# A change to a kernel

A Trainium2 kernel in raw Bass. Each change is traced through the code before it is run; then its result is given, and at the end why.

## The inputs

The reference program's inputs, by name, type and shape:

~~~text
L0_attn_x: float32 [8, 512, 128]
L0_attn_Wq: float32 [128, 128]
L0_attn_bq: float32 [128]
L0_attn_Wk: float32 [128, 128]
L0_attn_bk: float32 [128]
L0_attn_Wv: float32 [128, 128]
L0_attn_bv: float32 [128]
L0_attn_Wo: float32 [128, 128]
L0_attn_bo: float32 [128]
L0_ffn_W1: float32 [512, 128]
L0_ffn_b1: float32 [512]
L0_ffn_W2: float32 [128, 512]
L0_ffn_b2: float32 [128]
~~~

## The kernel

This version passes the check below. Parts that the changes do not touch are left out, as marked.

~~~python
import itertools
from contextlib import ExitStack
import numpy as np
import concourse.bass as bass
from concourse import mybir
ALU = mybir.AluOpType
ACT = mybir.ActivationFunctionType
AX_X = mybir.AxisListType.X
F32 = mybir.dt.float32
F32R = mybir.dt.float32r
F16 = mybir.dt.float16
BF16 = mybir.dt.bfloat16
P = 128
B, S, D = 8, 512, 128
H = 16
DH = D // H
F = 512
T = S // P
FT = F // P
QUAD = 4
NQ = H // QUAD
NPAIR = H // 2
PARTS = 2
PROD = PARTS * PARTS * DH
TILE_ROWS = 64
ROWS_EXP = TILE_ROWS
ROWS_MAX = ROWS_EXP - PARTS
STEPS = NPAIR * T
# ... lines 29 to 35 stand in the diff
ODD = 16
LN_EPS = 1e-5
Q_EPS = 1e-5
SCALE = float(DH) ** -0.5
STACK_LANDED = 16 * 4
ROWS_FILLED = 16 * 2
ROPE_STEPS = 5
SPLIT_STEPS = 2
FIRST_CONST_DMAS = 4
# ... lines 45 to 56 stand in the diff
    "e m out_T", "e m ffn1_stats@5 ffn1_up1", "e m", "e ffn1_up2 pv m", "e m ffn1_up3 pv max_T2", "e m", "e out m",
    "e m ffn1_down0", "e m ffn1_down1 attn_stats ffn2_stats", "e m", "e ffn1_down2 ffn1_down3 pv m", "e pv m",
    "e m max_T3 pv heads_copy0 ffn2_T", "e pv heads_T0 m", "e m ffn2_up0 pv ffn2_up1", "e m", "e v m", "e pv ffn2_up2 m",
# ... lines 60 to 70 left out
def work(b, n):
    found = []
    for word in PLANS[b][n].split():
        name, _, ahead = word.partition("@")
        name, part = (name[:-1], int(name[-1])) if name[-1].isdigit() else (name, 0)
        j = b + (int(ahead) if ahead else AHEAD.get(name.split("_")[0], 0))
# ... lines 77 to 83 stand in the diff
def first_ffn(part, j, banks):
    count = {"T": 1, "up": FT, "down": T}[part]
# ... lines 86 to 105 stand in the diff
END_FILL_SPLIT = 8
END_FILL_HIDDEN = 6
# ... lines 108 to 111 left out
        for use in work(*divmod(n, STEPS)):
# ... lines 113 to 118 left out
PLACE = {what: place for place, what in enumerate(SCORE_ORDER)}
def wait(engine, semaphore, value):
    if value > 0:
        engine.wait_ge(semaphore, value)
def macaron_layer(nc, x, w_qk, b_qk, wv, bv, wo, bo, w1, b1, w2, b2, ident, rope_cos, rope_sin, out):
    with ExitStack() as ctx:
        def sb(name, shape, dt=F32):
            return ctx.enter_context(nc.sbuf_tensor(name, shape, dt))
        def psum(name, shape, dt=F32):
            return ctx.enter_context(nc.psum_tensor(name, shape, dt))
        def sem(name):
            return ctx.enter_context(nc.semaphore(name))
        resid = sb("resid", [P, B * T, D])
        probs = sb("probs", [P, RING, QUAD, S])
        q_stack = sb("q_stack", [P, 2, NPAIR, S], F32R)
        k_stack = sb("k_stack", [P, 2, NPAIR, S], F32R)
# ... lines 135 to 140 left out
        w_proj = sb("w_proj", [P, 6, D])
        b1_col = sb("b1_col", [P, FT])
        bqk_col = sb("bqk_col", [P, 4])
# ... lines 144 to 146 left out
        ident_f = sb("ident_f", [P, P])
        ones_f = sb("ones_f", [P, P])
        cos_t = sb("cos_t", [P, S])
        sin_t = sb("sin_t", [P, S])
# ... lines 151 to 153 left out
        normed = {n: sb(f"normed_{n}", [P, T, D]) for n in ("ffn1", "attn", "ffn2")}
        stats = {n: sb(f"stats_{n}", [P, T, 6]) for n in normed}
        mean_var = {n: sb(f"mean_var_{n}", [P, T, 2]) for n in normed}
        var_eps = {n: sb(f"var_eps_{n}", [P, T]) for n in normed}
        rstd = {n: sb(f"rstd_{n}", [P, T]) for n in normed}
        xb = {n: sb(f"xb_{n}", [P, T, D]) for n in ("ffn1", "out", "ffn2")}
# ... lines 160 to 162 left out
        x_T = sb("x_T", [P, S])
        qk = {n: sb(f"{n}_32", [P, S]) for n in "qk"}
        qk_swap = {n: sb(f"{n}_swap", [P, S]) for n in "qk"}
        qk_parts = {n: sb(f"{n}_parts", [P, PARTS, S], F32R) for n in "qk"}
        rope_a = {n: sb(f"rope_a_{n}", [P, S]) for n in "qk"}
        rope_b = {n: sb(f"rope_b_{n}", [P, S]) for n in "qk"}
# ... lines 169 to 176 stand in the diff
        attn_out = sb("attn_out", [P, T, 2, NPAIR * DH])
        attn_T = sb("attn_T", [P, S])
        unit = psum("unit", [P, UNITS, 2, S])
        heads_acc = psum("heads_acc", [P, S])
        side = psum("side", [P, S])
        scratch = {n: nc.dram_tensor(f"{n}_scratch", [2, PARTS, PARTS, P, S], F32, kind="Internal").ap() for n in "qk"}
        s_x = [sem(f"x_landed_{j}") for j in range(B)]
        s_ident = sem("ident_landed")
# ... lines 185 to 187 left out
        s_const = sem("q_k_rope_consts_landed")
        s_late = sem("v_out_consts_landed")
# ... lines 190 to 192 left out
        s_rows_fill = [sem(f"stack_rows_filled_{k}") for k in ("even", "odd")]
        s_zeros = {n: sem(f"{n}_stack_slots_set_to_zero") for n in "qk"}
        s_v_fill = sem("v_heads_filled_with_constants")
# ... lines 196 to 202 left out
        s_stats = {n: sem(f"stats_done_{n}") for n in normed}
        s_var = {n: sem(f"var_ready_{n}") for n in normed}
        s_vareps = {n: sem(f"var_eps_ready_{n}") for n in normed}
        s_rstd = {n: sem(f"rstd_ready_{n}") for n in normed}
        s_normed = {n: sem(f"normed_{n}_ready") for n in normed}
        s_xb = {n: sem(f"xb_{n}_ready") for n in xb}
        s_T = {n: sem(f"normed_T_{n}_in_psum") for n in normed}
        s_hi = {n: sem(f"x_hi_{n}_ready") for n in ("ffn1", "ffn2")}
        s_lo = {n: sem(f"x_lo_{n}_ready") for n in ("ffn1", "ffn2")}
        s_up = {n: sem(f"up_{n}_in_psum") for n in ("ffn1", "ffn2")}
        s_hid = {n: sem(f"hidden_{n}_ready") for n in ("ffn1", "ffn2")}
        s_down = {n: sem(f"down_{n}_in_psum") for n in ("ffn1", "ffn2")}
        s_x1 = sem("x1_ready")
# ... lines 216 to 218 left out
        s_qk_psum = {n: sem(f"{n}_in_psum") for n in "qk"}
        s_qk = {n: sem(f"{n}_32_ready") for n in "qk"}
        s_swap = {n: sem(f"{n}_swap_landed") for n in "qk"}
        s_rope = {n: sem(f"{n}_rope_steps") for n in "qk"}
        s_first_psum = sem("first_q_k_projections_in_psum")
        s_first_rope = {n: sem(f"{n}_first_rope_steps") for n in "qk"}
        s_first_hi = {n: sem(f"{n}_first_hi_ready") for n in "qk"}
        s_first_lo = {n: sem(f"{n}_first_lo_ready") for n in "qk"}
        s_scratch = {n: sem(f"{n}_scratch_landed") for n in "qk"}
        s_stack_first = [sem(f"first_quads_landed_{k}") for k in ("even", "odd")]
        s_stack = [sem(f"stack_landed_{k}") for k in ("even", "odd")]
        s_v_psum = sem("v_in_psum")
        s_v = sem("v_heads_filled")
# ... lines 232 to 241 stand in the diff
        s_scoresT = sem("scores_T_in_psum")
        s_exp = sem("probs_ready")
# ... lines 244 to 273 left out
        def bank_of(b):
            if b == HEADS_BANK:
                return heads_acc[:]
            return side[:] if b == 0 else unit[:, UNITS - 1 - (b - 1) // 2, (b - 1) % 2, :]
        def tokens_of(b):
            return bank_of(b).rearrange("p (t d) -> p t d", t=T)
        def unit_of(use):
            return unit[:, use % UNITS, :, :]
        def unit_free(use):
            if use < UNITS:
                return None
            what, n = SCORE_ORDER[use - UNITS]
            return (s_max if what == "max" else s_exp), n + 1
# ... lines 287 to 294 stand in the diff
                return s_qk[name], index
            if name in ("q_first", "k_first"):
                return s_first_rope[name[0]], arg + 1
            if name in ("ffn1_up", "ffn2_up"):
                return s_hid[name[:4]], index * FT + (arg + 1)
            if name in ("ffn1_T", "ffn2_T"):
                return s_lo[name[:4]], index + 1
# ... lines 302 to 308 stand in the diff
        def end_up_bank(h, f):
            return bank_of(1 + 2 * h + f // 2)[:, f % 2 * (S // 2):(f % 2 + 1) * (S // 2)]
# ... lines 311 to 313 left out
        def ln_apply(engine, n, j):
            engine.wait_ge(s_rstd[n], j + 1)
            wait(engine, s_T[n], j)
            for t in range(T):
                engine.tensor_scalar(normed[n][:, t, :], resid[:, j * T + t, :], mean_var[n][:, t, 0:1],
                                     rstd[n][:, t:t + 1], ALU.subtract, ALU.mult).then_inc(s_normed[n], 1)
        def rotate_begin(engine, n, j):
# ... lines 321 to 327 stand in the diff
            done = (j - 1) * ROPE_STEPS
            engine.wait_ge(s_swap[n], j * 32)
            engine.tensor_tensor(rope_b[n][:], qk_swap[n][:], sin_t[:], ALU.mult).then_inc(s_rope[n], 1)
            engine.wait_ge(s_rope[n], done + 2)
            engine.tensor_tensor(rope_a[n][:], rope_a[n][:], rope_b[n][:], ALU.add).then_inc(s_rope[n], 1)
        def rope_parts(engine, n, j):
# ... lines 334 to 339 stand in the diff
                                 ALU.subtract).then_inc(s_rope[n], 1)
        def part_to_scratch(engine, n, j, c):
            to = scratch[n][j % 2, c, :, :, :] if n == "q" else scratch[n][j % 2, :, c, :, :]
            part = qk_parts[n][:, c, :].bitcast(F32).unsqueeze(1).to_broadcast([P, PARTS, S])
            engine.dma_start(to.rearrange("c p t -> p c t"), part).then_inc(s_scratch[n], 16)
        def rows_to_stack(engine, n, j, e, hs, landed):
            tile = q_stack if n == "q" else k_stack
            products = scratch[n][j % 2].rearrange("q k (d e h) t -> (q k d) e (h t)", d=DH, e=2)
            engine.dma_start(tile[64 * e:64 * e + PROD, j % 2, hs, :].bitcast(F32).rearrange("p h t -> p (h t)"),
                             products[:, e, hs.start * S:hs.stop * S]).then_inc(landed, 16)
        @block.sync
        def _(sp):
# ... lines 352 to 364 left out
            for n, w in enumerate((wv, wo)):
                sp.dma_start(w_proj[:, 4 + n, :], w).then_inc(s_late, 16)
            load_x(2)
            for j in range(3, B):
# ... lines 369 to 386 stand in the diff
                    part_to_scratch(sp, n, j, c)
            def stack(j, hs, landed):
                for n in "qk":
                    sp.wait_ge(s_scratch[n], (j + 1) * 16 * PARTS)
                if j == 1:
                    sp.wait_ge(s_zeros["q"], 2)
                wait(sp, s_scoresT, (j - 1) * STEPS)
                for e in range(2):
                    for n in "kq":
                        rows_to_stack(sp, n, j, e, hs, landed)
            def max_row(quad):
                g = quad % NQ
                sp.wait_ge(s_maxT, quad)
# ... lines 400 to 420 stand in the diff
                    max_row(1)
                    swap("q", 1)
                if on("values", b):
                    to_scratch("k", b + 1)
                if 0 < b < B:
                    max_row(b * NQ + 1)
# ... lines 427 to 451 left out
        def _(pe):
            def scores_of(k):
                if k >= ALL_STEPS:
                    return
# ... lines 456 to 465 stand in the diff
                for e in range(2):
                    part = slice(64 * e, 64 * e + ROWS_MAX)
                    mm = pe.matmul(to[:, e, :], q_stack[part, quad // NQ % 2, pair, t * P:(t + 1) * P],
                                   k_stack[part, quad // NQ % 2, pair, :],
                                   start=True, stop=True)
                mm.then_inc(s_scores, 1)
            def scores_T_of(n):
                quad, r = divmod(n, QSTEPS)
                pair = (quad % NQ) * 2 + r % 2
                kt = r // 2
# ... lines 476 to 482 stand in the diff
                to = unit_of(PLACE["exp", n])
                for e in range(2):
                    part = slice(64 * e, 64 * e + ROWS_EXP)
# ... lines 486 to 489 left out
            def values(burst):
                quad, kt = divmod(burst, T)
                b, g = divmod(quad, NQ)
# ... lines 493 to 499 stand in the diff
                for j in range(QUAD):
                    at = (kt * 2 + half) * QUAD + j
# ... lines 502 to 505 left out
            def side_work(use):
# ... lines 507 to 511 left out
                if held[b] is not None and not (name.endswith("_down") and arg):
                    pe.wait_ge(*bank_taken(*held[b]))
# ... lines 514 to 524 stand in the diff
                elif name == "heads_T":
                    pe.wait_ge(s_heads, index * 2 + arg + 1)
# ... lines 527 to 529 left out
                elif name == "out_T":
                    pe.wait_ge(s_attn, (index + 1) * 2)
                    for t in range(T):
# ... lines 533 to 548 stand in the diff
                    for t in range(T):
                        mm = pe.matmul(to[:, t * P:(t + 1) * P], lhs[:, t * P:(t + 1) * P], w_proj[:, w, :],
# ... lines 551 to 557 left out
                elif name.endswith("_down"):
                    if arg == 0:
                        pe.wait_ge(s_hid[which], (index + 1) * FT)
                    for n in range(FT):
                        mm = pe.matmul(to[:, arg * P:(arg + 1) * P], hidden[:, n, arg * P:(arg + 1) * P],
# ... lines 563 to 568 stand in the diff
                    pe.matmul(heads_acc[:, 0:2 * P], some[:, 0:P], some, start=True, stop=True)
            pe.wait_ge(s_ones, 1)
# ... lines 571 to 575 left out
            for use in PROLOGUE:
                if use[:3] == ("ffn1_up", 0, 0):
                    pe.wait_ge(s_wq, 1)
                if use[:3] == ("ffn1_down", 0, 0):
# ... lines 580 to 606 stand in the diff
                for use in work(*divmod(n, STEPS)):
                    if use[0] == "e":
                        scores_T_of(n)
                    elif use[0] == "m":
                        scores_of(next(maxima))
# ... lines 612 to 620 stand in the diff
                values(last_burst)
            pe.wait_ge(*bank_taken(*held[0]))
# ... lines 623 to 665 left out
        def _(act):
            def side_part(use):
                if use is None:
                    return
# ... lines 670 to 679 stand in the diff
                elif name == "attn_T":
                    act.wait_ge(s_T["attn"], index + 1)
                    act.activation(x_T[:], of, ACT.Copy).then_inc(s_xT, 1)
                elif name in ("ffn1_T", "ffn2_T"):
                    act.wait_ge(s_T[which], index + 1)
                    act.activation(x_hi[:], of, ACT.Copy).then_inc(s_hi[which], 1)
                elif name in ("q", "k"):
                    act.wait_ge(s_qk_psum[name], index)
                    wait(act, s_rope[name], (index - 1) * ROPE_STEPS)
                    n = "qk".index(name)
                    act.activation(qk[name][:], of, ACT.Identity, bias=bqk_col[:, n:n + 1]).then_inc(s_qk[name], 1)
                elif name.endswith("_up"):
                    act.wait_ge(s_up[which], index * FT + (arg + 1))
                    act.activation(hidden[:, arg, :], of, ACT.Relu, bias=b1_col[:, arg:arg + 1]).then_inc(s_hid[which], 1)
                elif name == "out_T":
                    act.wait_ge(s_outT_psum, index + 1)
                    act.activation(attn_T[:], of, ACT.Copy).then_inc(s_outT, 1)
            def exps(n):
# ... lines 698 to 701 left out
                act.activation(probs[:, burst % RING, 2 * pp:2 * pp + 2, :], unit_of(PLACE["exp", n]), ACT.Exp,
                               scale=SCALE).then_inc(s_exp, 1)
            def take_heads(half):
# ... lines 705 to 714 stand in the diff
            act.activation(hidden[:, 0, :], w1_raw[:], ACT.Abs, accum_out=abs_sum[:, 0:1]).then_inc(s_abs, 1)
            act.wait_ge(s_w2, 16)
            act.activation(hidden[:, 1, :], w2_raw[:].rearrange("p n d -> p (n d)"), ACT.Abs,
# ... lines 718 to 756 stand in the diff
            act.wait_ge(s_headsT, B * 2 - 1)
            for h, cols in enumerate(end_columns):
                act.activation(heads[:, cols], heads_acc[:, cols], ACT.Copy).then_inc(s_end_heads, 1)
# ... lines 760 to 774 left out
        def _(dve):
            def ln_stats(n, j):
                if n == "ffn1":
                    dve.wait_ge(s_x[j], 16)
                else:
                    dve.wait_ge(s_x1 if n == "attn" else s_x2, j + 1)
                for t in range(T):
                    dve.bn_stats(stats[n][:, t, :], resid[:, j * T + t, :]).then_inc(s_stats[n], 1)
                dve.wait_ge(s_stats[n], (j + 1) * T)
                wait(dve, s_normed[n], j * T)
                for t in range(T):
                    dve.bn_aggr(mean_var[n][:, t, :], stats[n][:, t, :]).then_inc(s_var[n], 1)
# ... lines 787 to 796 stand in the diff
                whole = maxima[:, quad % 2, :, :]
                dve.tensor_scalar(max_parts[:, :, 0, :], whole, 1.0, 0.0, ALU.mult, ALU.add).then_inc(s_split, 1)
# ... lines 799 to 815 left out
            def side_part(use):
# ... lines 817 to 841 left out
                elif name.endswith("_down") and arg == T - 1:
                    dve.wait_ge(s_down[which], index + 1)
                    dve.wait_ge(s_xb[which], index + 1)
                    dve.tensor_tensor(batch_rows(index), tokens_of(b), xb[which][:], ALU.add)\
                       .then_inc(s_x1 if which == "ffn1" else s_y, 1)
# ... lines 847 to 852 stand in the diff
            dve.tensor_scalar(thr[:, 0, :], side[:, 0:2], 1.0 / (F * D), Q_EPS, ALU.mult, ALU.add).then_inc(s_thr, 1)
# ... lines 854 to 870 left out
            dve.tensor_scalar(b2_half[:], rows[:, 2:3, :], 0.5, None, ALU.mult).then_inc(s_b2h, 1)
            ln_apply(dve, "ffn1", 1)
# ... lines 873 to 914 stand in the diff
                    else:
                        side_part(use)
# ... lines 917 to 959 left out
        def _(pool):
# ... lines 961 to 977 left out
            pool.wait_ge(s_v_fill, 1)
            pool.memset(v_heads[:].rearrange("p b h w -> p (b h) w")[:, :, DH:WIN:2 * ODD], 1.0).then_inc(s_v_fill, 1)
# ... lines 980 to 990 stand in the diff
            ln_rstd("ffn1", 3)
            ln_apply(pool, "ffn1", 3)
# ... lines 993 to 1069 left out
~~~

## The check

Each version is built for the chip and then run in the instruction-level simulator with its race detector on. The run must end, and the outputs must be finite and agree with the reference within bounds. A version can fail by a data race, a semaphore race, a deadlock, NaN or inf, wrong values, a read of memory that it has not written, or a refusal by the build. The simulator fills memory that was never written with NaN and refuses most reads of bytes that still belong to an earlier tile.

## Change 1, to the kernel above

~~~diff
--- before.py
+++ after.py
@@ -29,7 +29,7 @@
 QSTEPS = 2 * T
 ALL_STEPS = B * STEPS
 ALL_QUADS = B * NQ
-OPEN_MAX = 8
+OPEN_MAX = 6
 RING = 4
 UNITS = 3
 WIN = 48
@@ -45,12 +45,13 @@
 LATE_CONST_DMAS = 4
 AHEAD = {"ffn1": 4, "attn": 2, "k": 2, "q": 2, "v": 1, "out": -1, "ffn2": -1}
 FIRST = [
-    "e m fill1", "e m first_max_T1", "e m m fill2 attn_T@1", "e m m fill2 k@1", "e m m q@1", "e m m ffn1_T@3",
-    "e m pv m max_T1", "e m pv m ffn1_up0@3", "e m pv ffn1_up1@3", "e m pv ffn1_up2@3", "e m ffn1_up3@3",
-    "e m pv max_T2 ffn1_stats", "e m ffn1_down0@3 ffn1_down1@3", "e pv m ffn1_down2@3 ffn1_down3@3 ", "e m", "e pv m v",
-    "e m attn_stats ffn1_T", "e m pv", "e m heads_copy0 ffn1_up0", "e m max_T3 ffn1_stats@5", "e pv m ffn1_up1",
-    "e m heads_T0 pv", "e m ffn1_up2 ffn1_up3", "e m pv ffn1_down0", "e m ffn1_down1 ffn1_down2 ffn1_down3", "e m pv",
-    "e m max_T4", "e pv m attn_T", "e m k", "e pv m", "e m q", "e m pv",
+    "e m ffn1_T@2", "e m", "e m ffn1_up0@2 attn_stats@1", "e m ffn1_up1@2 first_rows1", "e m m ffn1_up2@2",
+    "e m m ffn1_up3@2 ffn1_stats@3", "e m pv m ffn1_down0@2 ffn1_down1@2", "e m pv m ffn1_down2@2 ffn1_down3@2 attn_T@1",
+    "e m pv m max_T1 k@1", "e m pv ffn1_T@3 m", "e m q@1 m", "e m pv m ffn1_up0@3", "e m max_T2 ffn1_stats ffn1_up1@3",
+    "e pv m ffn1_up2@3", "e m ffn1_up3@3", "e pv m v", "e m attn_stats ffn1_down0@3 ffn1_down1@3", "e m pv",
+    "e m heads_copy0 ffn1_down2@3 ffn1_down3@3 ", "e m max_T3 ffn1_stats@5 ffn1_T", "e pv m ffn1_up0",
+    "e m heads_T0 pv ffn1_up1", "e m ffn1_up2 ffn1_up3", "e m pv ffn1_down0", "e m ffn1_down1 ffn1_down2 ffn1_down3",
+    "e m pv", "e m max_T4", "e pv m attn_T", "e m k", "e pv m", "e m q", "e m pv",
 ]
 STEADY = [
     "e m ffn1_T", "e m", "e pv m heads_copy1@-1 ffn1_up0", "e m pv max_T1", "e m", "e heads_T1@-1 pv m", "e m pv",
@@ -77,7 +78,7 @@
         if name == "max_T":
             part, j = 0, b * NQ + part
         if 0 <= j < (ALL_QUADS if name == "max_T" else B):
-            found.append((name, part, j, HEADS_BANK if name == "first_max_T" else 0))
+            found.append((name, part, j, 0))
     return found
 def on(kind, b):
     return {"ffn1": b + 4 < B, "proj": b + 2 < B, "values": b + 1 < B, "post": b > 0}[kind]
@@ -86,20 +87,24 @@
     return [(f"ffn1_{part}", t, j, banks[t % len(banks)]) for t in range(count)]
 PROLOGUE = (first_ffn("T", 0, [0]) + first_ffn("up", 0, [1, 2, 3, 4]) + first_ffn("down", 0, [5])
             + first_ffn("T", 1, [0]) + first_ffn("up", 1, [1, 2, 3, 4])
-            + [("attn_T", 0, 0, 0), ("k_first", 0, 0, 5), ("k_first", 1, 0, 6), ("q_first", 0, 0, 1), ("q_first", 1, 0, 2),
-               ("v", 0, 0, 3)]
-            + first_ffn("down", 1, [4]) + first_ffn("T", 2, [0]) + first_ffn("up", 2, [1, 2, 3, 0]))
+            + [("attn_T", 0, 0, 0), ("k_first", 0, 0, 5), ("k_first", 1, 0, 6)])
+HALF = S // 2
+Q_HALVES = [(part, half, 1 + part) for half in range(2) for part in range(2)]
 SIDE_BANKS = 7
 HEADS_BANK = SIDE_BANKS
-BESIDE_MAX = dict(zip((0, 1, 2, 3), first_ffn("down", 2, [0])))
-BESIDE_MAX_TAKEN = 7
-FIRST_MAX_T = {6: 0}
+WHOLE, FIRST_HALF, SECOND_HALF = slice(0, S), slice(0, HALF), slice(HALF, S)
+SPREAD = [("k", 0, WHOLE, 3), ("q", 0, FIRST_HALF, HEADS_BANK), ("k", 1, WHOLE, 4), ("q", 0, SECOND_HALF, 0),
+          ("q", 1, WHOLE, HEADS_BANK)]
+SPREAD_SET = 2 * 2 * PARTS + 1
+SPREAD_OF_HEADS, SPREAD_OF_SIDE = 2, 4
+MAX_NEEDS = [2, 3, 4, 4, 5, 5, 5, 5]
+OPENING_DOWN = ("ffn1_down", 0, 1, 0)
+OPENING = [("v", 0, 0, 0), ("fill", 4), ("spread", 0), ("spread", 1), ("spread", 2), ("max", 0), ("spread", 3), ("max", 1),
+           ("spread", 4), ("max", 2), ("ffn1_down", 0, 1, 0), ("max", 3), ("ffn1_down", 1, 1, 0), ("max", 4),
+           ("rows_spread", 0), ("max", 5), ("ffn1_down", 2, 1, 0), ("rows_max", 0), ("ffn1_down", 3, 1, 0)]
+BESIDE_MAX_TAKEN = 5
 FILL = {("ffn1_up", 0, 0): 8, ("k_first", 0, 0): 6}
 FILL_FIRST = 20
-FILL_BEFORE_MAX = 10
-FILL_BETWEEN_MAX = 4
-FILL_BEFORE_EXP = 14
-FILL_BESIDE_EXP = 4
 END_FILL_HEADS = 4
 END_FILL_OUT = 4
 END_FILL_NORM = 24
@@ -169,8 +174,11 @@
         minus_rows = sb("minus_rows", [PARTS, S])
         maxima = sb("maxima", [P, 2, 2, QSTEPS])
         max_parts = sb("max_parts", [P, 2, PARTS, QSTEPS], F32R)
-        first_parts = sb("first_parts", [P, 2, 2, PARTS, T], F32R)
-        first_max_T = [sb(f"first_max_T_{p}", [2 * PARTS * T, P]) for p in range(2)]
+        spread = sb("spread", [P, 2, 2, PARTS, P], F32R)
+        ident_r = sb("ident_r", [P, P], F32R)
+        minus_col = sb("minus_col", [P, 1])
+        minus_parts = sb("minus_parts", [P, 2, PARTS])
+        max_cols = sb("max_cols", [P, T, P], F32R)
         max_T = sb("max_T", [2 * PARTS * QSTEPS, P])
         heads = sb("heads", [P, S])
         sums_inv = sb("sums_inv", [P, T, NPAIR])
@@ -232,10 +240,16 @@
         s_scores = sem("scores_in_psum")
         s_max = sem("maxima_done")
         s_split = sem("max_split_steps")
+        s_blank = sem("spread_and_max_cols_set_to_zero")
+        s_spread = sem("spread_patterns_set")
+        s_minus = sem("minus_col_steps")
+        s_spread_psum = sem("first_operands_spread_in_psum")
+        s_first_stack = sem("first_operands_in_stack")
         s_first_split = sem("first_max_split_steps")
-        s_first_maxT_psum = sem("first_max_T_in_psum")
-        s_first_maxT = sem("first_max_T_ready")
-        s_first_maxrow = [sem(f"first_max_rows_landed_{p}") for p in range(2)]
+        s_first_rows_psum = sem("first_max_rows_in_psum")
+        s_first_rows = sem("first_max_rows_in_stack")
+        s_first_down = sem("first_down_halves_in_psum")
+        s_first_x1 = sem("first_x1_half_ready")
         s_maxT_psum = sem("max_T_in_psum")
         s_maxT = sem("max_T_ready")
         s_maxrow = sem("max_rows_landed")
@@ -287,8 +301,6 @@
         def bank_taken(name, arg, index, _):
             if name == "max_T":
                 return s_maxT, index
-            if name == "first_max_T":
-                return s_first_maxT, arg + 1
             if name == "heads_T":
                 return s_attn, index * 2 + arg + 1
             if name in ("q", "k"):
@@ -302,7 +314,9 @@
             return {"attn_T": s_xT, "v": s_v, "out_T": s_outT, "out": s_x2,
                     "ffn1_down": s_x1, "ffn2_down": s_y}[name], index + 1
         def stacked(j, g):
-            return (s_stack_first if g == 0 else s_stack)[j % 2], (j // 2 + 1) * STACK_LANDED
+            return (s_stack_first if g == (1 if j == 0 else 0) else s_stack)[j % 2], (j // 2 + 1) * STACK_LANDED
+        def spread_to(n, pair, cols):
+            return (q_stack if n == "q" else k_stack)[:, 0, pair, cols]
         last = B - 1
         ends = [slice(h * T // 2, (h + 1) * T // 2) for h in range(2)]
         end_columns = [slice(h * S // 2, (h + 1) * S // 2) for h in range(2)]
@@ -321,7 +335,7 @@
             done = (j - 1) * ROPE_STEPS
             engine.wait_ge(s_qk[n], j)
             if j == 1:
-                engine.wait_ge(s_first_lo[n], 1)
+                engine.wait_ge(s_first_lo[n], 2 if n == "q" else 1)
             wait(engine, s_rope[n], done)
             engine.tensor_tensor(rope_a[n][:], qk[n][:], cos_t[:], ALU.mult).then_inc(s_rope[n], 1)
         def rotate_end(engine, n, j):
@@ -334,6 +348,8 @@
             done = (j - 1) * ROPE_STEPS
             engine.wait_ge(s_rope[n], done + 3)
             wait(engine, s_scratch[n], j * 16 * PARTS)
+            if j == 1:
+                engine.wait_ge(s_first_rows_psum, 2)
             engine.tensor_scalar(qk_parts[n][:, 0, :], rope_a[n][:], 1.0, 0.0, ALU.mult, ALU.add).then_inc(s_rope[n], 1)
             engine.wait_ge(s_rope[n], done + 4)
             engine.tensor_tensor(qk_parts[n][:, 1, :], rope_a[n][:], qk_parts[n][:, 0, :].bitcast(F32),
@@ -369,18 +385,21 @@
                 load_x(j)
             def minus_between(slot):
                 sp.wait_ge(s_zeros["k"], slot + 1)
+                pairs = slice(2 if slot == 0 else 0, NPAIR)
                 for e in range(2):
-                    to = k_stack[TILE_ROWS * e + ROWS_MAX:TILE_ROWS * (e + 1), slot, :, :].bitcast(F32)
-                    sp.dma_start(to, minus_rows[:].unsqueeze(1).to_broadcast([PARTS, NPAIR, S])).then_inc(s_rows_fill[slot], 16)
+                    to = k_stack[TILE_ROWS * e + ROWS_MAX:TILE_ROWS * (e + 1), slot, pairs, :].bitcast(F32)
+                    sp.dma_start(to, minus_rows[:].unsqueeze(1).to_broadcast([PARTS, pairs.stop - pairs.start, S]))\
+                      .then_inc(s_rows_fill[slot], 16)
             sp.wait_ge(s_row_values, 1)
             minus_between(0)
+            minus_between(1)
             def swap(n, j):
                 sp.wait_ge(s_qk[n], j)
                 sp.dma_start(qk_swap[n][0:P // 2, :], qk[n][P // 2:P, :]).then_inc(s_swap[n], 16)
                 sp.dma_start(qk_swap[n][P // 2:P, :], qk[n][0:P // 2, :]).then_inc(s_swap[n], 16)
             def to_scratch(n, j):
                 if j > 1:
-                    sp.wait_ge(*stacked(j - 2, 0))
+                    sp.wait_ge(*stacked(j - 2, 1 if j == 2 else 0))
                     sp.wait_ge(*stacked(j - 2, NQ - 1))
                 for c in range(PARTS):
                     sp.wait_ge(s_rope[n], (j - 1) * ROPE_STEPS + ROPE_STEPS - PARTS + c + 1)
@@ -400,21 +419,14 @@
                 for e in range(2):
                     sp.dma_start(q_stack[64 * e + ROWS_MAX:64 * e + ROWS_EXP, quad // NQ % 2, g * 2:(g + 1) * 2, :].bitcast(F32),
                                  max_T[e * PARTS * QSTEPS:(e + 1) * PARTS * QSTEPS, :]).then_inc(s_maxrow, 16)
-            for c, ready in enumerate((s_first_hi["k"], s_first_lo["k"])):
-                sp.wait_ge(ready, 1)
-                part_to_scratch(sp, "k", 0, c)
-            sp.wait_ge(s_scratch["k"], 16 * PARTS)
-            for e in range(2):
-                rows_to_stack(sp, "k", 0, e, slice(0, 2), s_stack_first[0])
-            sp.wait_ge(*stacked(0, 0))
+            for n, parts in (("k", 1), ("q", 2)):
+                for c, ready in enumerate((s_first_hi[n], s_first_lo[n])):
+                    sp.wait_ge(ready, parts)
+                    part_to_scratch(sp, n, 0, c)
+            sp.wait_ge(s_zeros["k"], 1)
             sp.wait_ge(s_zeros["q"], 1)
-            stack(0, slice(2, NPAIR), s_stack[0])
-            minus_between(1)
-            for p in range(2):
-                sp.wait_ge(s_first_maxT, p + 1)
-                for e in range(2):
-                    sp.dma_start(q_stack[64 * e + ROWS_MAX:64 * e + ROWS_EXP, 0, p, :].bitcast(F32),
-                                 first_max_T[p][e * PARTS * T:(e + 1) * PARTS * T, :]).then_inc(s_first_maxrow[p], 16)
+            stack(0, slice(2, 4), s_stack_first[0])
+            stack(0, slice(4, NPAIR), s_stack[0])
             for b in range(B + 1):
                 if b == 0:
                     swap("k", 1)
@@ -456,10 +468,12 @@
                 quad, r = divmod(k, QSTEPS)
                 pair = (quad % NQ) * 2 + r // T
                 t = r % T
-                if r == 0:
+                if quad == 0:
+                    pe.wait_ge(s_first_stack, MAX_NEEDS[r])
+                elif r == 0:
                     pe.wait_ge(*stacked(*divmod(quad, NQ)))
-                    if quad == NQ:
-                        pe.wait_ge(s_rows_fill[1], ROWS_FILLED)
+                    if quad in (1, NQ):
+                        pe.wait_ge(s_rows_fill[quad // NQ], ROWS_FILLED)
                 if (free := unit_free(PLACE["max", k])) is not None:
                     pe.wait_ge(*free)
                 to = unit_of(PLACE["max", k])
@@ -476,7 +490,7 @@
                 if quad == 0:
                     pair, kt = divmod(r, T)
                     if kt == 0:
-                        pe.wait_ge(s_first_maxrow[pair], 32)
+                        pe.wait_ge(s_first_rows, pair + 1)
                 elif r == 0:
                     pe.wait_ge(s_maxrow, quad * 32)
                 pe.wait_ge(*unit_free(PLACE["exp", n]))
@@ -493,7 +507,7 @@
                 half, odd = divmod(g, 2)
                 pe.wait_ge(s_exp, T + burst + 1 if quad == 0 else 2 * (burst + 1))
                 if burst == 0:
-                    pe.wait_ge(s_first_maxT, 2)
+                    pe.wait_ge(s_first_rows, 2)
                 if kt == 0 and not odd:
                     pe.wait_ge(s_v, b + 1)
                     wait(pe, s_heads, quad // 2)
@@ -514,11 +528,7 @@
                 held[b] = use
                 to = bank_of(b)
                 which = name.split("_")[0]
-                if name == "first_max_T":
-                    pe.wait_ge(s_first_split, (arg + 1) * SPLIT_STEPS)
-                    pe.transpose(to[0:2 * PARTS * T, 0:P], first_parts[:, arg, :, :, :].bitcast(F32).rearrange("p e c t -> p (e c t)"),
-                                 ident_f[:]).then_inc(s_first_maxT_psum, 1)
-                elif name == "max_T":
+                if name == "max_T":
                     pe.wait_ge(s_split, index * SPLIT_STEPS)
                     pe.transpose(to[0:2 * PARTS * QSTEPS, 0:P], max_parts[:].bitcast(F32).rearrange("p e c n -> p (e c n)"),
                                  ident_f[:]).then_inc(s_maxT_psum, 1)
@@ -533,16 +543,19 @@
                         mm = pe.transpose(to[:, t * P:(t + 1) * P], attn_out[:, t, :, :].rearrange("p g d -> p (g d)"), ident_f[:])
                     mm.then_inc(s_outT_psum, 1)
                 elif name in ("ffn1_T", "attn_T", "ffn2_T"):
-                    pe.wait_ge(s_normed[which], (index + 1) * T)
+                    if index > 0:
+                        pe.wait_ge(s_normed[which], (index + 1) * T)
                     for t in range(T):
+                        if index == 0:
+                            pe.wait_ge(s_normed[which], t + 1)
                         mm = pe.transpose(to[:, t * P:(t + 1) * P], normed[which][:, t, :], ident_f[:])
                     mm.then_inc(s_T[which], 1)
                 elif name in ("q", "k"):
                     pe.wait_ge(s_xT, index + 1)
                     pe.matmul(to, w_proj[:, "qk".index(name), :], x_T[:], start=True, stop=True).then_inc(s_qk_psum[name], 1)
-                elif name in ("q_first", "k_first"):
+                elif name == "k_first":
                     pe.wait_ge(s_xT, 1)
-                    pe.matmul(to, w_proj[:, 2 * arg + "qk".index(name[0]), :], x_T[:], start=True, stop=True).then_inc(s_first_psum, 1)
+                    pe.matmul(to, w_proj[:, 2 * arg + 1, :], x_T[:], start=True, stop=True).then_inc(s_first_psum, 1)
                 elif name in ("v", "out"):
                     lhs, w = (x_T, 4) if name == "v" else (attn_T, 5)
                     pe.wait_ge(s_xT if name == "v" else s_outT, index + 1)
@@ -563,6 +576,8 @@
                                        w2_q[:, n, :], start=(n == 0), stop=(n == FT - 1))
                     if arg == T - 1:
                         mm.then_inc(s_down[which], 1)
+                    elif which == "ffn1" and index == 0 and arg == T // 2 - 1:
+                        mm.then_inc(s_first_down, 1)
             def fill(count):
                 some = ones_f[:].bitcast(BF16)
                 for _ in range(count):
@@ -580,27 +595,60 @@
                     pe.wait_ge(s_wq, 2)
                 if use[:3] == ("k_first", 0, 0):
                     pe.wait_ge(s_const, 16 * FIRST_CONST_DMAS)
-                if use[0] == "v":
-                    pe.wait_ge(s_late, 16 * LATE_CONST_DMAS)
                 fill(FILL.get(use[:3], 0))
                 side_work(use)
-            fill(FILL_BEFORE_MAX)
-            pe.wait_ge(s_rows_fill[0], ROWS_FILLED)
-            for k in range(OPEN_MAX):
-                if k in FIRST_MAX_T:
-                    side_work(("first_max_T", FIRST_MAX_T[k], 0, HEADS_BANK))
-                if k < UNITS:
-                    for b in (SIDE_BANKS - 2 - 2 * k, SIDE_BANKS - 1 - 2 * k):
+            for part, half, b in Q_HALVES:
+                if half == 0:
+                    pe.wait_ge(*bank_taken(*held[b]))
+                cols = slice(half * HALF, (half + 1) * HALF)
+                pe.matmul(bank_of(b)[:, cols], w_proj[:, 2 * part, :], x_T[:, cols], start=True, stop=True).then_inc(s_first_psum, 1)
+            def spread_over(n, pair, cols, to, last):
+                for c in range(PARTS):
+                    mm = pe.matmul(to, spread[:, pair, "qk".index(n), c, :], qk_parts[n][:, c, cols], start=(c == 0),
+                                   stop=(last and c == PARTS - 1))
+                return mm
+            def rows_spread(pair):
+                if pair == 0:
+                    pe.wait_ge(s_first_stack, len(SPREAD))
+                else:
+                    pe.wait_ge(s_first_rows, pair)
+                spread_over("q", pair, WHOLE, heads_acc[:], False)
+            def rows_max(pair):
+                pe.wait_ge(s_first_split, (pair + 1) * SPLIT_STEPS)
+                for t in range(T):
+                    mm = pe.matmul(heads_acc[:, t * P:(t + 1) * P], max_cols[:, t, :], ident_r[:], start=False, stop=(t == T - 1))
+                mm.then_inc(s_first_rows_psum, 1)
+            pe.wait_ge(s_late, 16 * LATE_CONST_DMAS)
+            pe.wait_ge(s_spread, SPREAD_SET)
+            for use in OPENING:
+                if use[0] == "fill":
+                    fill(use[1])
+                elif use[0] == "spread":
+                    n, pair, cols, b = SPREAD[use[1]]
+                    pe.wait_ge(s_first_lo[n], 2 if n == "q" and cols.stop == S else 1)
+                    if b == 0:
+                        pe.wait_ge(*bank_taken(*held[0]))
+                        held[0] = None
+                    elif b != HEADS_BANK:
                         pe.wait_ge(*bank_taken(*held[b]))
-                scores_of(k)
-                if k in BESIDE_MAX:
-                    side_work(BESIDE_MAX[k])
-                elif k < min(FIRST_MAX_T):
-                    fill(FILL_BETWEEN_MAX)
+                    elif use[1] == len(SPREAD) - 1:
+                        pe.wait_ge(s_first_stack, SPREAD_OF_HEADS)
+                    spread_over(n, pair, cols, bank_of(b)[:, cols], True).then_inc(s_spread_psum, 1)
+                elif use[0] == "max":
+                    if use[1] == 0:
+                        pe.wait_ge(s_first_rope["k"], 2)
+                    if use[1] == 2:
+                        pe.wait_ge(s_first_rope["q"], 5)
+                    scores_of(use[1])
+                elif use[0] == "rows_spread":
+                    rows_spread(use[1])
+                elif use[0] == "rows_max":
+                    rows_max(use[1])
+                else:
+                    if use == OPENING_DOWN:
+                        pe.wait_ge(s_first_stack, SPREAD_OF_SIDE)
+                    side_work(use)
             held[1:SIDE_BANKS] = [None] * (SIDE_BANKS - 1)
-            pe.wait_ge(s_first_maxT, 1)
-            fill(FILL_BEFORE_EXP)
-            pe.wait_ge(s_v_fill, 2)
             burst = 0
             maxima = itertools.count(OPEN_MAX)
             for n in range(ALL_STEPS):
@@ -612,9 +660,9 @@
                     elif use[0] == "pv":
                         values(burst)
                         burst += 1
-                    elif use[0] == "fill":
-                        pe.wait_ge(s_first_maxT, use[1])
-                        fill(FILL_BESIDE_EXP)
+                    elif use[0] == "first_rows":
+                        rows_spread(use[1])
+                        rows_max(use[1])
                     else:
                         side_work(use)
             for last_burst in range(burst, ALL_STEPS // 2):
@@ -670,10 +718,7 @@
                 name, arg, index, b = use
                 of = bank_of(b)
                 which = name.split("_")[0]
-                if name == "first_max_T":
-                    act.wait_ge(s_first_maxT_psum, arg + 1)
-                    act.activation(first_max_T[arg][:], of[0:2 * PARTS * T, 0:P], ACT.Copy).then_inc(s_first_maxT, 1)
-                elif name == "max_T":
+                if name == "max_T":
                     act.wait_ge(s_maxT_psum, index)
                     wait(act, s_maxrow, (index - 1) * 32)
                     act.activation(max_T[:], of[0:2 * PARTS * QSTEPS, 0:P], ACT.Copy).then_inc(s_maxT, 1)
@@ -705,10 +750,25 @@
                 act.wait_ge(s_pv, (half + 1) * 2 * T)
                 wait(act, s_headsT, half)
                 act.activation(heads[:], heads_acc[:], ACT.Copy).then_inc(s_heads, 1)
-            def zeros(n, slot):
+            def zeros(n, slot, pairs, done):
                 tile = q_stack if n == "q" else k_stack
-                act.activation(tile[:, slot, :, :].rearrange("p h t -> p (h t)"), ones_f[:, 0:1].to_broadcast([P, NPAIR * S]),
-                               ACT.Copy, scale=0.0).then_inc(s_zeros[n], 1)
+                cols = (pairs.stop - pairs.start) * S
+                fill = act.activation(tile[:, slot, pairs, :].rearrange("p h t -> p (h t)"), ones_f[:, 0:1].to_broadcast([P, cols]),
+                                      ACT.Copy, scale=0.0)
+                if done:
+                    fill.then_inc(s_zeros[n], 1)
+            def first_hi(n, cols):
+                act.activation(qk_parts[n][:, 0, cols], rope_a[n][:, cols], ACT.Copy).then_inc(s_first_hi[n], 1)
+            def take_spread(place):
+                n, pair, cols, b = SPREAD[place]
+                act.wait_ge(s_spread_psum, place + 1)
+                if n == "k":
+                    act.activation(spread_to(n, pair, cols), bank_of(b)[:, cols], ACT.Identity, bias=minus_col[:]).then_inc(s_first_stack, 1)
+                else:
+                    act.activation(spread_to(n, pair, cols), bank_of(b)[:, cols], ACT.Copy).then_inc(s_first_stack, 1)
+            def take_rows(pair):
+                act.wait_ge(s_first_rows_psum, pair + 1)
+                act.activation(spread_to("q", pair, WHOLE), heads_acc[:], ACT.Copy).then_inc(s_first_rows, 1)
             act.dma_start(w1_raw[:], w1).then_inc(s_w1, 16)
             act.dma_start(w2_raw[:], w2.rearrange("(n p) d -> p n d", p=P)).then_inc(s_w2, 16)
             act.wait_ge(s_w1, 16)
@@ -718,39 +778,38 @@
                            accum_out=abs_sum[:, 1:2]).then_inc(s_abs, 1)
             act.wait_ge(s_b1, 16)
             act.wait_ge(s_ones, 1)
-            zeros("k", 0)
+            zeros("k", 0, slice(2, NPAIR), True)
             for use in PROLOGUE:
-                name, part, j, _ = use
                 if use[:3] == ("ffn1_T", 0, 1):
-                    zeros("q", 0)
-                if name in ("q_first", "k_first"):
-                    if part == 1:
-                        act.wait_ge(s_first_rope[name[0]], 3)
-                        act.activation(qk_parts[name[0]][:, 0, :], rope_a[name[0]][:], ACT.Copy).then_inc(s_first_hi[name[0]], 1)
-                elif name == "v":
-                    for c, ready in enumerate((s_first_hi["q"], s_first_lo["q"])):
-                        act.wait_ge(ready, 1)
-                        part_to_scratch(act, "q", 0, c)
-                elif name == "ffn1_T" and j == 2:
+                    zeros("q", 0, slice(2, NPAIR), True)
+                    zeros("k", 1, slice(0, 4), False)
+                if use[:3] == ("ffn1_up", 0, 1):
+                    zeros("k", 1, slice(4, NPAIR), True)
+                if use[0] != "k_first":
                     side_part(use)
-                    act.wait_ge(s_scratch["q"], 16 * PARTS)
-                    act.wait_ge(s_zeros["q"], 1)
-                    for e in range(2):
-                        rows_to_stack(act, "q", 0, e, slice(0, 2), s_stack_first[0])
-                else:
-                    side_part(use)
-            act.wait_ge(s_const, 16 * FIRST_CONST_DMAS)
-            zeros("k", 1)
-            zeros("q", 1)
-            side_part(("first_max_T", 0, 0, HEADS_BANK))
+            zeros("q", 1, slice(0, 4), False)
+            act.wait_ge(s_first_rope["k"], 3)
+            first_hi("k", WHOLE)
+            act.wait_ge(s_first_rope["q"], 3)
+            first_hi("q", FIRST_HALF)
+            act.wait_ge(s_minus, 3)
+            take_spread(0)
+            take_spread(1)
+            act.wait_ge(s_first_rope["q"], 6)
+            first_hi("q", SECOND_HALF)
+            take_spread(2)
+            take_spread(3)
+            take_spread(4)
+            zeros("q", 1, slice(4, NPAIR), True)
+            take_rows(0)
             for n in range(ALL_STEPS):
                 for use in work(*divmod(n, STEPS)):
                     if use[0] == "e":
                         exps(n)
                     elif use[0] == "heads_copy":
                         take_heads(use[2] * 2 + use[1])
-                    elif use[0] == "fill":
-                        continue
+                    elif use[0] == "first_rows":
+                        take_rows(use[1])
                     else:
                         side_part(use)
             act.wait_ge(s_pv, B * NQ * T)
@@ -787,10 +846,11 @@
             def split_first_max(p):
                 dve.wait_ge(s_max, (p + 1) * T)
                 whole = maxima[:, 0, :, p * T:(p + 1) * T]
-                dve.tensor_scalar(first_parts[:, p, :, 0, :], whole, 1.0, 0.0, ALU.mult, ALU.add).then_inc(s_first_split, 1)
+                hi, lo = (max_cols[:].rearrange("p t (e r) -> p e t r", e=2)[:, :, :, ROWS_MAX + c] for c in range(PARTS))
+                wait(dve, s_first_rows_psum, p)
+                dve.tensor_scalar(hi, whole, 1.0, 0.0, ALU.mult, ALU.add).then_inc(s_first_split, 1)
                 dve.wait_ge(s_first_split, p * SPLIT_STEPS + 1)
-                dve.tensor_tensor(first_parts[:, p, :, 1, :], whole, first_parts[:, p, :, 0, :].bitcast(F32),
-                                  ALU.subtract).then_inc(s_first_split, 1)
+                dve.tensor_tensor(lo, whole, hi.bitcast(F32), ALU.subtract).then_inc(s_first_split, 1)
             def split_max(quad):
                 dve.wait_ge(s_max, (quad + 1) * QSTEPS)
                 wait(dve, s_maxT_psum, quad - 1)
@@ -847,6 +907,8 @@
             dve.memset(ones_f[:], 1.0).then_inc(s_ones, 1)
             dve.memset(minus_rows[:], -1.0).then_inc(s_row_values, 1)
             dve.memset(minus_half[:], -0.5).then_inc(s_minus_half, 1)
+            dve.memset(spread[:].bitcast(F32), 0.0).then_inc(s_blank, 1)
+            dve.memset(max_cols[:].bitcast(F32), 0.0).then_inc(s_blank, 1)
             ln_stats("ffn1", 0)
             ln_apply(dve, "ffn1", 0)
             dve.wait_ge(s_gamma, 1)
@@ -873,42 +935,65 @@
             ln_stats("ffn1", 2)
             dve.wait_ge(s_late, 16 * LATE_CONST_DMAS)
             dve.tensor_copy(bv_rows[:], rows[:, 0:1, :].to_broadcast([P, T, D])).then_inc(s_bv, 1)
-            side_part(("ffn1_down", T - 1, 0, 5))
-            ln_stats("attn", 0)
+            dve.wait_ge(s_ident, 16)
+            dve.tensor_scalar(minus_parts[:], ident_f[:].rearrange("p (e r) -> p e r", e=2)[:, :, ROWS_MAX:], -1.0, None,
+                              ALU.mult).then_inc(s_minus, 1)
+            dve.wait_ge(s_minus, 1)
+            dve.tensor_tensor(minus_parts[:, 0, :], minus_parts[:, 0, :], minus_parts[:, 1, :], ALU.add).then_inc(s_minus, 1)
+            dve.wait_ge(s_minus, 2)
+            dve.tensor_tensor(minus_col[:], minus_parts[:, 0, 0:1], minus_parts[:, 0, 1:2], ALU.add).then_inc(s_minus, 1)
+            for h, ts in enumerate(ends):
+                dve.wait_ge(*((s_first_down, 1) if h == 0 else (s_down["ffn1"], 1)))
+                dve.wait_ge(s_xb["ffn1"], 1)
+                ready = s_first_x1 if h == 0 else s_x1
+                dve.tensor_tensor(resid[:, ts, :], tokens_of(5)[:, ts, :], xb["ffn1"][:, ts, :], ALU.add).then_inc(ready, 1)
+                dve.wait_ge(ready, 1)
+                for t in range(ts.start, ts.stop):
+                    dve.bn_stats(stats["attn"][:, t, :], resid[:, t, :]).then_inc(s_stats["attn"], 1)
+            dve.wait_ge(s_stats["attn"], T)
+            for t in range(T):
+                dve.bn_aggr(mean_var["attn"][:, t, :], stats["attn"][:, t, :]).then_inc(s_var["attn"], 1)
             side_part(("ffn1_T", 0, 1, 0))
             ln_apply(dve, "attn", 0)
+            def first_rope(n, part, cols, b, use):
+                c = 2 * part + "qk".index(n)
+                dve.wait_ge(s_first_psum, use)
+                dve.scalar_tensor_tensor(out=(rope_a, rope_b)[part][n][:, cols], in0=bank_of(b)[:, cols], scalar=bqk_col[:, c:c + 1],
+                                         in1=(cos_t, sin_t)[part][:, cols], op0=ALU.add, op1=ALU.mult).then_inc(s_first_rope[n], 1)
+            def first_sum(n, cols, done):
+                dve.wait_ge(s_first_rope[n], done)
+                dve.tensor_tensor(rope_a[n][:, cols], rope_a[n][:, cols], rope_b[n][:, cols], ALU.add).then_inc(s_first_rope[n], 1)
+            def first_lo(n, cols, parts):
+                dve.wait_ge(s_first_hi[n], parts)
+                dve.tensor_tensor(qk_parts[n][:, 1, cols], rope_a[n][:, cols], qk_parts[n][:, 0, cols].bitcast(F32), ALU.subtract)\
+                   .then_inc(s_first_lo[n], 1)
             dve.wait_ge(s_const, 16 * FIRST_CONST_DMAS)
-            first_banks = {(name[0], part): bank_of(b) for name, part, _, b in PROLOGUE if name.endswith("_first")}
-            for use, n in enumerate("kq"):
-                for part, (to, by) in enumerate(((rope_a, cos_t), (rope_b, sin_t))):
-                    c = 2 * part + "qk".index(n)
-                    dve.wait_ge(s_first_psum, 2 * use + part + 1)
-                    dve.scalar_tensor_tensor(out=to[n][:], in0=first_banks[n, part], scalar=bqk_col[:, c:c + 1], in1=by[:],
-                                             op0=ALU.add, op1=ALU.mult).then_inc(s_first_rope[n], 1)
-                dve.wait_ge(s_first_rope[n], 2)
-                dve.tensor_tensor(rope_a[n][:], rope_a[n][:], rope_b[n][:], ALU.add).then_inc(s_first_rope[n], 1)
-            for n in "kq":
-                dve.wait_ge(s_first_hi[n], 1)
-                dve.tensor_tensor(qk_parts[n][:, 1, :], rope_a[n][:], qk_parts[n][:, 0, :].bitcast(F32), ALU.subtract)\
-                   .then_inc(s_first_lo[n], 1)
+            first_rope("k", 0, WHOLE, 5, 1)
+            first_rope("k", 1, WHOLE, 6, 2)
+            first_sum("k", WHOLE, 2)
+            first_rope("q", 0, FIRST_HALF, 1, 3)
+            first_rope("q", 1, FIRST_HALF, 2, 4)
+            first_sum("q", FIRST_HALF, 2)
+            first_lo("k", WHOLE, 1)
+            first_rope("q", 0, SECOND_HALF, 1, 5)
+            first_lo("q", FIRST_HALF, 1)
+            first_rope("q", 1, SECOND_HALF, 2, 6)
+            first_sum("q", SECOND_HALF, 5)
             dve.wait_ge(s_v_fill, 2)
             dve.wait_ge(s_bv, 1)
-            side_part(("v", 0, 0, 3))
-            ln_apply(dve, "ffn1", 2)
-            side_part(("ffn1_down", T - 1, 1, 4))
-            side_part(("ffn1_T", 0, 2, 0))
-            ln_stats("attn", 1)
-            ln_stats("ffn1", 3)
+            side_part(("v", 0, 0, 0))
+            first_lo("q", SECOND_HALF, 2)
+            dve.wait_ge(s_blank, 2)
             for k in range(OPEN_MAX):
                 max_of(k)
                 if k == BESIDE_MAX_TAKEN:
-                    side_part(BESIDE_MAX[max(BESIDE_MAX)])
+                    side_part(OPENING[-1])
             further = itertools.count(OPEN_MAX)
             for n in range(ALL_STEPS):
                 for use in work(*divmod(n, STEPS)):
                     if use[0] == "m":
                         max_of(next(further))
-                    elif use[0] == "fill":
+                    elif use[0] == "first_rows":
                         continue
                     elif use[0].endswith("_stats"):
                         ln_stats(use[0].split("_")[0], use[2])
@@ -980,11 +1065,24 @@
             pool.wait_ge(s_minus_half, 1)
             ln_rstd("ffn1", 0)
             ln_rstd("ffn1", 1)
+            pool.wait_ge(s_ident, 16)
+            pool.wait_ge(s_blank, 1)
+            channels = ident_f[:].rearrange("p (d e h) -> p e d h", d=DH, e=2)
+            for pair in range(2):
+                for n in "kq":
+                    for c in range(PARTS):
+                        pattern = spread[:, pair, "qk".index(n), c, :].rearrange("p (e r) -> p e r", e=2)[:, :, 0:PROD]
+                        pattern = pattern.rearrange("p e (q k d) -> p e q k d", q=PARTS, k=PARTS)
+                        to = pattern[:, :, c, :, :] if n == "q" else pattern[:, :, :, c, :]
+                        pool.tensor_scalar(to, channels[:, :, :, pair].unsqueeze(2).to_broadcast([P, 2, PARTS, DH]), 1.0, 0.0,
+                                           ALU.mult, ALU.add).then_inc(s_spread, 1)
+            pool.tensor_scalar(ident_r[:], ident_f[:], 1.0, 0.0, ALU.mult, ALU.add).then_inc(s_spread, 1)
             pool.wait_ge(s_b2h, 1)
             add_bias("ffn1", 0)
             ln_rstd("ffn1", 2)
             ln_rstd("attn", 0)
             add_bias("ffn1", 1)
+            ln_apply(pool, "ffn1", 2)
             ln_rstd("attn", 1)
             ln_apply(pool, "attn", 1)
             add_bias("ffn1", 2)
~~~

### Trace

1. Inventory by hunk.
- `OPEN_MAX` goes from 8 to 6, and `FIRST` is rewritten.
- `first_max_T` uses are gone, and every side use that `work` builds now gets bank 0.
- PROLOGUE is shortened. `Q_HALVES` (banks 1, 2), `SPREAD` (banks 3, 7, 4, 0, 7), `MAX_NEEDS` and `OPENING` are new.
- SBUF gains `spread`, `ident_r`, `minus_col`, `minus_parts` and `max_cols`. Semaphores gain `s_blank`, `s_spread`, `s_minus`, `s_spread_psum`, `s_first_stack`, `s_first_rows_psum`, `s_first_rows`, `s_first_down` and `s_first_x1`.
- `stacked`, `rotate_begin`, `rope_parts`, `minus_between` and `to_scratch` are altered.
- SP: scratch and stack of batch 0 now cover only pairs 2 and up.
- PE: `scores_of`/`scores_T_of` waits, spread matmuls, `rows_max`, half q projections.
- ACT: split zero fills, `take_spread`, `take_rows`.
- DVE: `max_cols` writes, minus column, halved first x1, halved rope.
- Pool: spread patterns, `ident_r`, and `ln_apply(pool, "ffn1", 2)`.

2. Counts in `FIRST`. The "m" words per entry are 1,1,1,1,2,2,2,2,2,2,2,2,1, then 1 each for the remaining 19 entries: 21 + 19 = 40. With `OPEN_MAX` = 6 the total is 46. The old list has 38, plus 8, also 46. Entries number 32 = `STEPS` (`NPAIR * T` = 8·4). The "pv" words number 15 in both. The totals close.

3. Spread layout. `channels` is p (d e h), so the pattern for `pair` puts channel (d, e, h=pair) at row 64e + 16q + 8k + d. For q the part index is q=c, for k it is k=c. `part_to_scratch` and "(q k d)" in `rows_to_stack` give the same rows. The pool increments are 2·2·2 + 1 = 9 = `SPREAD_SET`. `pool.wait_ge(s_blank, 1)` orders the patterns behind the memset of `spread`. `minus_col` is -1 at partitions 62, 63, 126 and 127 after `s_minus` 3. Closed.

4. Does `scores_of` overwrite a bank still being read? Max 0 uses unit 0 = banks 5, 6. `s_first_rope["k"]` ≥ 2 means both k ropes have been read. Max 1 uses banks 3, 4, and `MAX_NEEDS[1]` = 3 covers takes 0 to 2. Max 2 uses banks 1, 2, and `s_first_rope["q"]` ≥ 5 covers the four half reads (increments 1, 2, 4, 5). Max 4 needs 5 takes, and spread 4 is issued before it. These close.

5. Opening order across engines. ACT does hi(k), hi(q first), take 0, take 1, hi(q second), takes 2 to 4. DVE does sum(k), sum(q first), lo(k), lo(q first), sum(q second), v, lo(q second). PE issues v first, so DVE passes `s_v_psum`. Spread 3 waits for `s_first_lo["q"]` ≥ 2, which needs hi(q second) after take 1, and spread 1 has been issued by then. `rows_max(0)` needs `s_first_split` 2, hence the four maxima of pair 0, already issued. No cycle here.

6. `first_rows1` sits in entry 3. `split_first_max(1)` needs `s_max` 8. Maxima 6 and 7 are issued in entries 0 and 1. `rows_spread(1)` waits for `s_first_rows` 1. `take_rows(1)` rewrites pair 1 only after the matmuls that depend on `s_first_split` 4, so all pair 1 maxima scores have been read. Score step n=4 waits for `s_first_rows` 2, and entry 3 comes before it. Closed.

7. Shared banks. `Q_HALVES` issues bank 1 cols 0:256, bank 2 cols 0:256, bank 1 cols 256:512 and bank 2 cols 256:512 with no wait between halves. DVE may read bank 1 cols 0:256 once `s_first_psum` is 3, while the fifth matmul may still be writing the other half. The same shape appears in bank 5: `s_first_down` is raised after token tile 1, and PE goes on with tiles 2 and 3. The Trainium skill's PSUM page says two engines on one bank and quadrant at once is a collision, even at disjoint columns. No semaphore orders these. The bytes are disjoint and k rope work delays the first DVE q read, so whether the accesses overlap depends on timing. Possible, not certain.

8. Batch 0 stack. `stacked(0, 1)` is `s_stack_first[0]` at 64, fed by four DMAs of `stack(0, slice(2, 4), ...)`. `stacked(0, 2)` is `s_stack[0]` at 64, fed by the other four. `s_rows_fill[0]` reaches 32 from two DMAs. `s_zeros["k"]` reaches 2 before `minus_between(1)`. `rope_parts` for j=1 waits for `s_first_rows_psum` 2, so `qk_parts` is no longer needed by the spread. Closed.

9. Where do the later `max_T` words stand against the first score step of each quad? `QSTEPS` = 8, so quad 1 begins at n=8, quad 2 at 16, quad 3 at 24. Indexing the new `FIRST` from 0:
- 0 `ffn1_T@2`
- 1 `e m`
- 2 `ffn1_up0@2`
- 3 `first_rows1`
- 4 `ffn1_up2@2`
- 5 `ffn1_up3@2`
- 6 `ffn1_down0@2`
- 7 `attn_T@1`
- 8 `"e m pv m max_T1 k@1"`

`max_T2` is in entry 12 and `max_T3` in entry 19, both early enough. `max_T1` is in entry 8, behind that entry's "e". In the old list it stood in entry 6, before n=8.

10. Does n=8 really need it? The PE loop runs `for use in work(*divmod(n, STEPS))` and calls `scores_T_of(n)` at "e". At n=8, `divmod(8, 8)` gives quad 1, r 0. The branch `elif r == 0: pe.wait_ge(s_maxrow, quad * 32)` waits for 32. The printed increments of `s_maxrow` are the two DMAs in `max_row`, which first do `sp.wait_ge(s_maxT, quad)`, here 1. `s_maxT` is incremented by ACT's `max_T` copy after `act.wait_ge(s_maxT_psum, index)`, and `s_maxT_psum` by the PE transpose in `side_work(("max_T", 0, 1, 0))`.

11. Could an earlier use supply it? `max_T` has index `b * NQ + part`. No `max_T` word precedes entry 8, and neither PROLOGUE nor `OPENING` holds one. The new first-quad path increments `s_first_rows`, not `s_maxT` or `s_maxrow`. So `s_maxrow` is 0 when PE reaches n=8. PE takes its stream in program order, so the transpose behind that wait is never issued. The chain is PE on `s_maxrow`, SP on `s_maxT`, ACT on `s_maxT_psum`, and back to PE. SP's earlier `swap("k", 1)` is stuck too, since `k@1` also lies behind the wait.

12. DVE does not break the chain: the maxima of quad 1 are complete in entry 6 (6 + 10 = 16), so `split_max(1)` can finish, but it feeds only the transpose that PE cannot reach.

13. Weighing. The cycle in steps 9 to 11 occurs on every schedule at score step 8. The shared-bank accesses of step 7 come earlier but depend on overlap in time and touch disjoint bytes. The forecast is a deadlock, with PE waiting for the maximum rows of quad 1 ahead of its own transpose of them.

Verdict before the run: it deadlocks (chance of passing: 4 in 100).

### Result

The version failed with a data race.

~~~text
PsumBankConflict: PSUM bank conflict (core 0): DVE READ(unit) and the earlier PE WRITE(unit) both use PSUM bank 0, partitions 0-31, and nothing orders them: the earlier instruction is PE instruction #57 and engine DVE is only synchronized with PE instructions through #49.
Prior Instruction I-505 :  PE Matmult out=[dt.float32@unit_set+384:[[3072, 128], [1, 128]]] in=[dt.float32@w2_q_set+384:[[512, 128], [1, 128]], dt.float32@hidden_set+1920:[[2048, 128], [1, 128]]] start_tensor_calc=False stop_tensor_calc=True tile_size=(128, 128) tile_position=(0, 0)  update:S[down_ffn1_in_psum]++1
Current Instruction I-5055 : DVE TensorTensor wait:S[xb_ffn1_ready]>=1 out=[dt.float32@resid_set:[[4096, 128], [1, 256]]] in=[dt.float32@unit_set:[[3072, 128], [1, 256]], dt.float32@xb_ffn1_set:[[512, 128], [1, 256]]] op=AluOpType.add  update:S[first_x1_half_ready]++1
~~~

## Trying a fix

Step 7 found it: I-505 (PE #57, raising `down_ffn1_in_psum`) writes the bank that I-5055 reads after `s_first_down`, synchronized only through #49. The second half needs its own bank. `Q_HALVES` repeats the slip in banks 1 and 2; steps 9 to 11 find the cycle also mended.

~~~diff
--- before.py
+++ after.py
@@ -47,6 +47,6 @@
 FIRST = [
     "e m ffn1_T@2", "e m", "e m ffn1_up0@2 attn_stats@1", "e m ffn1_up1@2 first_rows1", "e m m ffn1_up2@2",
-    "e m m ffn1_up3@2 ffn1_stats@3", "e m pv m ffn1_down0@2 ffn1_down1@2", "e m pv m ffn1_down2@2 ffn1_down3@2 attn_T@1",
-    "e m pv m max_T1 k@1", "e m pv ffn1_T@3 m", "e m q@1 m", "e m pv m ffn1_up0@3", "e m max_T2 ffn1_stats ffn1_up1@3",
+    "e m m ffn1_up3@2 ffn1_stats@3", "e m pv m max_T1 ffn1_down0@2 ffn1_down1@2", "e m pv m ffn1_down2@2 ffn1_down3@2 attn_T@1",
+    "e m pv m k@1", "e m pv ffn1_T@3 m", "e m q@1 m", "e m pv m ffn1_up0@3", "e m max_T2 ffn1_stats ffn1_up1@3",
     "e pv m ffn1_up2@3", "e m ffn1_up3@3", "e pv m v", "e m attn_stats ffn1_down0@3 ffn1_down1@3", "e m pv",
     "e m heads_copy0 ffn1_down2@3 ffn1_down3@3 ", "e m max_T3 ffn1_stats@5 ffn1_T", "e pv m ffn1_up0",
@@ -86,5 +86,5 @@
     count = {"T": 1, "up": FT, "down": T}[part]
     return [(f"ffn1_{part}", t, j, banks[t % len(banks)]) for t in range(count)]
-PROLOGUE = (first_ffn("T", 0, [0]) + first_ffn("up", 0, [1, 2, 3, 4]) + first_ffn("down", 0, [5])
+PROLOGUE = (first_ffn("T", 0, [0]) + first_ffn("up", 0, [1, 2, 3, 4]) + first_ffn("down", 0, [5, 5, 6, 6])
             + first_ffn("T", 1, [0]) + first_ffn("up", 1, [1, 2, 3, 4])
             + [("attn_T", 0, 0, 0), ("k_first", 0, 0, 5), ("k_first", 1, 0, 6)])
@@ -430,6 +430,6 @@
             for b in range(B + 1):
                 if b == 0:
+                    max_row(1)
                     swap("k", 1)
-                    max_row(1)
                     swap("q", 1)
                 if on("values", b):
@@ -947,5 +947,5 @@
                 dve.wait_ge(s_xb["ffn1"], 1)
                 ready = s_first_x1 if h == 0 else s_x1
-                dve.tensor_tensor(resid[:, ts, :], tokens_of(5)[:, ts, :], xb["ffn1"][:, ts, :], ALU.add).then_inc(ready, 1)
+                dve.tensor_tensor(resid[:, ts, :], tokens_of(5 + h)[:, ts, :], xb["ffn1"][:, ts, :], ALU.add).then_inc(ready, 1)
                 dve.wait_ge(ready, 1)
                 for t in range(ts.start, ts.stop):
@@ -972,6 +972,6 @@
             first_rope("k", 1, WHOLE, 6, 2)
             first_sum("k", WHOLE, 2)
-            first_rope("q", 0, FIRST_HALF, 1, 3)
-            first_rope("q", 1, FIRST_HALF, 2, 4)
+            first_rope("q", 0, FIRST_HALF, 1, 5)
+            first_rope("q", 1, FIRST_HALF, 2, 6)
             first_sum("q", FIRST_HALF, 2)
             first_lo("k", WHOLE, 1)
~~~

Down tiles 2 and 3 go to bank 6, so `s_first_down` now guards a finished bank; both `k_first` writes still wait for `s_x1`. Counts 5 and 6 cover each whole q bank. `max_T1` follows maximum 15 in entry 6, before the down group takes bank 0, and SP stores its rows without waiting for `k@1`. The left-out SP and Pool order is the main remaining risk, so a pass is likely but not sure. Chance of passing: 68 in 100.

The patched version passed the check.

The run confirms that the patched version passes the check; it was not run on a chip. `[5, 5, 6, 6]` with `tokens_of(5 + h)` cures the reported race and keeps the halved sum. Counts 5 and 6 give up overlap between the first q rope steps and the later q matmuls; issuing `Q_HALVES` part by part would let bank 1 go at count 4. No run tested the q or `max_T1` and `max_row(1)` hunks alone.

## Why change 1 failed

The deciding rule is in the PSUM page of the Trainium skill, and the message applies it: two engines must be ordered per bank and quadrant, not per address. Before the change, one `side_part` at tile T-1 waited for `s_down`, after all four tiles.

On a trn2 chip, if the read and the writes overlapped in one quadrant of the bank, `PSUM_COLLISION` would be raised and the read could return wrong data. Not run.

The trace in hindsight. Step 7 found the reported pair, then called it "Possible, not certain" because overlap "depends on timing". Step 13 ranked it below the deadlock on that ground. A detector that objects when nothing orders two accesses needs no overlap, as the message's "nothing orders them" shows. The race is also met in the prologue, before score step 8. Step 1 also errs on the batch 0 scratch: `part_to_scratch` still stores all the channels, and of the two it is the `stack` calls that cover only pairs 2 and up.

The deadlock of steps 9 to 11 stands on the printed lines, but no run showed it, because the race stopped the first one. The patched version lacks it: `max_T1` is in entry 6, and `max_row(1)` comes before `swap("k", 1)`, which would otherwise wait for `k@1` in entry 8.

Step 7's q halves were two further unordered pairs, one in bank 1 and one in bank 2, not reported. In the patched version DVE reads each of these banks only after both of its halves are written.

To carry over. When a change signals a consumer on another engine after part of a PSUM bank is written, check whether anything orders the producer's later writes to the same bank and quadrant against the consumer's access. If nothing does, rank the pair as a race under the checker, even at disjoint columns.
